# A change to a kernel

A Trainium2 kernel in raw Bass. Each change is traced through the code before it is run; then its result is given, and at the end why.

## The inputs

From the reference program:

~~~python
kernel_name = 'mk_adj_resnorm_d2_adj_r2_402dfb'
_drawn_inputs = setup_inputs
def setup_inputs(seed: int=0):
    np.random.seed(seed)
    _w = jnp.asarray
    def _rec_inputs():
        import jax
        import jax.numpy as jnp
        _gk = jax.random.key(seed)
        x = -0.0005207 + 1.001 * jax.random.normal(jax.random.fold_in(_gk, 1), (8192, 128), jnp.float32)
        _a = jax.random.bernoulli(jax.random.fold_in(_gk, 2), 0.000976562, (8192, 8192))
        _a = jnp.logical_or(_a, jnp.swapaxes(_a, -1, -2))
        _a = jnp.logical_or(_a, jnp.eye(8192, dtype=bool))
        _af = _a.astype(jnp.float32)
        _af = _af * jax.random.uniform(jax.random.fold_in(_gk, 3), (8192, 8192), jnp.float32, 0.05, 1)
        adj = _af
        return (x, adj)
    x, adj = _rec_inputs()
    def _L0_gnn_setup():
        import jax, jax.numpy as jnp
        import numpy as np
        N = 8192
        F_IN = 128
        F_OUT = 128
        key = jax.random.key(seed)
        k1, k2, k3, k4 = jax.random.split(key, 4)
        x = jax.random.normal(k1, (N, F_IN), dtype=jnp.float32)
        adj = jax.random.uniform(k2, (N, N), dtype=jnp.float32)
        bound = 1.0 / np.sqrt(2 * F_IN)
        W = jax.random.uniform(k3, (F_OUT, 2 * F_IN), minval=-bound, maxval=bound, dtype=jnp.float32)
        b = jax.random.uniform(k4, (F_OUT,), minval=-bound, maxval=bound, dtype=jnp.float32)
        return {'x': x, 'adj': adj, 'W': W, 'b': b}
    _L0_gnn_all = _L0_gnn_setup()
    _L0_gnn_in = {k: v for k, v in _L0_gnn_all.items() if k in ('W', 'b')}
    del _L0_gnn_all
    def _L1_gnn_setup():
        import jax, jax.numpy as jnp
        import numpy as np
        N = 4096
        IN_DIM = 128
        OUT_DIM = 128
        EDGE_P = 0.002
        key = jax.random.key(seed)
        k1, k2, k3, k4 = jax.random.split(key, 4)
        H = jax.random.normal(k1, (N, IN_DIM), dtype=jnp.float32)
        A = (jax.random.uniform(k2, (N, N)) < EDGE_P).astype(jnp.float32)
        limit = np.sqrt(6.0 / (IN_DIM + OUT_DIM)).astype(np.float32)
        W = jax.random.uniform(k3, (OUT_DIM, IN_DIM), minval=-limit, maxval=limit, dtype=jnp.float32)
        bound = 1.0 / np.sqrt(IN_DIM)
        b = jax.random.uniform(k4, (OUT_DIM,), minval=-bound, maxval=bound, dtype=jnp.float32)
        return {'H': H, 'A': A, 'W': W, 'b': b}
    _L1_gnn_all = _L1_gnn_setup()
    _L1_gnn_in = {k: v for k, v in _L1_gnn_all.items() if k in ('W', 'b')}
    del _L1_gnn_all
    return {'x': x, 'adj': adj, 'L0_gnn_W': _L0_gnn_in['W'], 'L0_gnn_b': _L0_gnn_in['b'], 'L1_gnn_W': _L1_gnn_in['W'], 'L1_gnn_b': _L1_gnn_in['b']}
def setup_inputs(seed=0):
    import zlib
    import numpy as np
    out = dict(_drawn_inputs(seed))
    spreads = {}
    factors = {}
    for name, (base, spread) in spreads.items():
        noise = np.random.default_rng([zlib.crc32(name.encode()), seed]).standard_normal(out[name].shape)
        drawn = base * np.exp(spread * noise) if base else spread * noise
        out[name] = jnp.asarray(drawn.astype(out[name].dtype))
    for name, factor in factors.items():
        out[name] = (out[name] * factor).astype(out[name].dtype)
    return out
~~~

## The kernel

This version passes the check below.

~~~python
import concourse.bass as bass
from concourse import mybir
from contextlib import ExitStack, nullcontext
P = 128
F = 128
MB = 512
KC = MB // P
SB = 4
RAW = 4
HALF = KC // 2
RING = 4
EPS = 1e-5
TINY = 1.2e-38
def two_layers(nc, tiles, x_t, w0_t, w1_t, b0, b1, eye, out):
    fp32, fp32r = mybir.dt.float32, mybir.dt.float32r
    ALU, ACT = mybir.AluOpType, mybir.ActivationFunctionType
    N = x_t.shape[1]
    NB = N // MB
    NS = NB // SB
    HALVES = 2 * NB
    XLOADS = RAW
    XCOLS = N // XLOADS
    LAST = F - 1
    ROWS1 = [(0, 0, 1), (0, 1, SB), (1, 0, 1), (1, 1, SB)] + [(s, 0, SB) for s in range(2, NS)]
    FIRST = HALVES // 2
    def row_tiles(s):
        return NB + SB * s
    def base1(s):
        return sum(SB * row_tiles(t) for t in range(s))
    def late_rows(s):
        return sum(SB * t for t in range(s))
    def row_halves(s):
        order = [(None, q) for q in range(FIRST)]
        order += [(u, q) for u in range(s) for q in range(2 * SB)]
        order += [(None, q) for q in range(FIRST, HALVES)]
        return [(k, u, q) for k, (u, q) in enumerate(order)]
    def column(q):
        return (q // 2 - SB) % NB
    def releases(s, r):
        return late_rows(s) + r * s + (SB * (s - 1) + r)
    PAIRS = [(0, 1), (1, NB // 2)]
    BASE2 = base1(NS)
    USUAL = dict(add=0, turn=1, low=3, fetch=4, norm=5, scale=7, g=8, round=9, split=10)
    EARLY = dict(add=0, turn=1, fetch=2, norm=2, low=3, g=4, scale=5, round=5, split=6)
    FINISH = dict(add=1, turn=2, relu=6, residual=7, scale=9)
    def pair_halves(first):
        order = [(0, q) for q in range(2 * SB)] + [(1, q) for q in range(2 * SB)]
        if first:
            order = order[:2 * SB - 2] + order[2 * SB:2 * SB + 2] + order[2 * SB - 2:2 * SB] + order[2 * SB + 2:]
        return [(k, row, q) for k, (row, q) in enumerate(order)]
    def finish_steps(first, k, pair):
        steps = []
        for name, after in FINISH.items():
            if first:
                if k == 2 * SB + 2 + after:
                    steps.append((name, 0))
            elif k % (2 * SB) == after % (2 * SB):
                steps.append((name, pair * 2 + k // (2 * SB) - 1 - after // (2 * SB)))
        return steps[::-1]
    LEFT0 = [name for name, after in FINISH.items() if 4 * SB <= 2 * SB + 2 + after and after < 2 * SB]
    LEFT_LAST = [name for name, after in FINISH.items() if after >= 2 * SB]
    def span(eng, lo, hi):
        return nullcontext(lo) if hi - lo == 1 else eng.Fori(lo, hi)
    x1_spill = nc.dram_tensor("x1_spill", (NB, P, KC * F), fp32, kind="Internal").ap()
    low_spill = nc.dram_tensor("low_spill", (NB, P, MB), fp32, kind="Internal").ap()
    out_v = out.rearrange("(i c p) f -> i p c f", c=KC, p=P)
    ctx = ExitStack()
    with ctx:
        def sb(name, shape, dt=fp32):
            return ctx.enter_context(nc.sbuf_tensor(name, shape, dt))
        def pb(name):
            return ctx.enter_context(nc.psum_tensor(name, [P, MB], fp32))
        def sem(name):
            return ctx.enter_context(nc.semaphore(name))
        z_hi = sb("z_hi", [P, NB, KC, F], fp32r)
        z_lo = sb("z_lo", [P, NB, KC, F], fp32r)
        g_hi = sb("g_hi", [P, NB, KC, F], fp32r)
        g_lo = sb("g_lo", [P, NB, KC, F], fp32r)
        raw = sb("raw", [P, RAW, KC * MB])
        a_hi = sb("a_hi", [P, RING, HALF, MB], fp32r)
        a_lo = sb("a_lo", [P, RING, HALF, MB], fp32r)
        acc_t = sb("acc_t", [P, MB])
        feat = sb("feat", [P, KC * F])
        x1 = sb("x1", [P, KC, F])
        h = sb("h", [P, KC, F])
        wide = sb("wide", [P, KC * F])
        low = sb("low", [P, MB])
        ws_t = sb("ws_t", [P, F])
        w1_sb = sb("w1_sb", [P, F])
        ident = sb("ident", [P, P])
        ident_r = sb("ident_r", [P, P], fp32r)
        averager = sb("averager", [P, P])
        not_last = sb("not_last", [P, 1])
        b1_bc = sb("b1_bc", [P, F])
        b0_col = sb("b0_col", [P, 1])
        b0_last = sb("b0_last", [P, 1])
        stats = sb("stats", [P, KC, 6])
        mean_var = sb("mean_var", [P, KC, 2])
        deg = sb("deg", [P, KC])
        deg_pos = sb("deg_pos", [P, KC])
        pow_in = sb("pow_in", [P, 2 * KC])
        pow_out = sb("pow_out", [P, 2 * KC])
        minus_half = sb("minus_half", [P, 2 * KC])
        dinv = sb("dinv", [P, NB * KC])
        wn_t = feat[:, 0:F]
        g_raw = wide[:, :].rearrange("p (c f) -> p c f", c=KC)
        x1_back = z_hi[:, :, :, :].bitcast(fp32)
        low_back = z_lo[:, :, :, :].bitcast(fp32).rearrange("p j c f -> p j (c f)")
        relu_v = feat[:, :].rearrange("p (c f) -> p c f", c=KC)
        acc0 = pb("acc0")
        acc1 = pb("acc1")
        acc2 = pb("acc2")
        ps_tr = pb("ps_tr")
        ps_hw = pb("ps_hw")
        ps_mean = pb("ps_mean")
        ps_late = [pb(f"ps_late{n}") for n in range(2)]
        ps_z = [*ps_late, ps_tr, ps_hw]
        tr_v = ps_tr[:, :].rearrange("p (c f) -> p c f", c=KC)
        hw_v = ps_hw[:, :].rearrange("p (c f) -> p c f", c=KC)
        s_const = sem("const_loaded")
        s_b0 = sem("b0_loaded")
        s_fill = sem("constants_filled")
        s_idr = sem("ident_r_ready")
        s_wnld = sem("wn_loaded")
        s_wn = sem("wn_shifted")
        s_w = sem("weights_shifted")
        s_raw = [sem(f"raw_loaded{n}") for n in range(RAW)]
        s_zp = sem("z_in_psum")
        s_zh = sem("z_hi_ready")
        s_z = sem("z_ready")
        s_hi = sem("a_hi_ready")
        s_lo = sem("a_lo_ready")
        s_used = sem("half_used")
        s_xt = sem("x_t_loaded")
        s_row = sem("layer0_row_done")
        s_ht = sem("h_t_ready")
        s_tr = sem("h_in_psum")
        s_h = sem("h_ready")
        s_stat = sem("stats_ready")
        s_rstd = sem("rstd_ready")
        s_dinv = sem("dinv_ready")
        s_x1 = sem("x1_ready")
        s_x1st = sem("x1_stored")
        s_hw = sem("hw_in_psum")
        s_gr = sem("g_raw_ready")
        s_gh = sem("g_hi_ready")
        s_g = sem("g_ready")
        s_lowown = sem("own_low_copied")
        s_lowsum = sem("late_low_summed")
        s_lateld = sem("late_low_loaded")
        s_latest = sem("late_low_stored")
        s_lowst = sem("low_stored")
        s_back = sem("x1_and_low_back")
        s_wmean = sem("w1_mean_in_psum")
        s_oa = sem("first_half_copied")
        s_ot = sem("acc_t_ready")
        s_relu = sem("relu_ready")
        s_y = sem("y_ready")
        s_x1free = sem("x1_free")
        s_lowfree = sem("low_free")
        s_yfree = sem("y_free")
        s_yst = sem("y_stored")
        s_dve = sem("dve_step")
        s_pool = sem("pool_step")
        s_apart = sem("wait_apart")
        block = ctx.enter_context(nc.Block())
        @block.sync
        def _(sp):
            def load_x(n):
                sp.dma_start(raw[:, n, 0:XCOLS], x_t[:, n * XCOLS:(n + 1) * XCOLS]).then_inc(s_raw[n], 16)
            sp.dma_start(wn_t, w0_t[F:2 * F, :]).then_inc(s_wnld, 16)
            load_x(0)
            sp.dma_start(ws_t[:, :], w0_t[0:F, :]).then_inc(s_const, 16)
            sp.dma_start(w1_sb[:, :], w1_t).then_inc(s_const, 16)
            sp.dma_start(ident[:, :], eye).then_inc(s_const, 16)
            sp.dma_start(b1_bc[:, :], b1.to_broadcast([P, F])).then_inc(s_const, 16)
            sp.dma_start(b0_col[:, :], b0).then_inc(s_const, 16)
            sp.dma_start(b0_last[:, :], b0[LAST:F, :].to_broadcast([P, 1])).then_inc(s_const, 16)
            for n in range(1, XLOADS):
                load_x(n)
            def load(used, n, tile):
                if not (isinstance(used, int) and used == 0):
                    sp.wait_ge(s_lo, 2 * used + 2 * (n - RAW) + 2)
                sp.dma_start(raw[:, n, :], tiles[bass.ds(tile, 1), :, :].rearrange("o p n -> p (o n)")
                             ).then_inc(s_raw[n], 16)
            for n in range(RAW):
                sp.wait_ge(s_zp, (n + 1) * (NB // XLOADS))
                load(0, n, n)
            with sp.Fori(1, SB * NB // RAW) as quad:
                for n in range(RAW):
                    load(quad * RAW, n, quad * RAW + n)
            for s in range(1, NS):
                with sp.Fori(0, SB) as r:
                    used = base1(s) + r * row_tiles(s)
                    row = SB * s + r
                    for k in range(0, row_tiles(s), RAW):
                        late = k // RAW - FIRST // 2 // RAW
                        if late < 0:
                            tile = row * NB + k
                        elif late < s:
                            tile = (SB * late + r) * NB + SB * s
                        else:
                            tile = row * NB + k - RAW * s
                        for n in range(RAW):
                            load(used + k, n, tile + n)
            for k, row, q in pair_halves(True)[::2]:
                used = BASE2 + k // 2
                load(used - used % RAW, used % RAW, row * NB + q // 2)
            with sp.Fori(2, NB) as row:
                for n in range(RAW):
                    load(BASE2 + SB * row, n, row * NB + n)
        @block.scalar
        def _(act):
            act.sem_inc(s_relu, 1)
            for j in range(NB):
                act.wait_ge(s_zp, j + 1)
                nc.scalar.activation(z_hi[:, j, :, 0:LAST],
                                     ps_z[j % len(ps_z)][:, :].rearrange("p (c f) -> p c f", c=KC)[:, :, 0:LAST],
                                     ACT.Copy).then_inc(s_zh, 1)
            act.wait_ge(s_const, 6 * 16)
            nc.scalar.activation(ident_r[:, :], ident[:, :], ACT.Copy).then_inc(s_idr, 1)
            def split(done, t, hh):
                if hh == 0:
                    act.wait_ge(s_raw[t % RAW], (16 // RAW) * done + 16 * (t // RAW + 2))
                q = 2 * done + 2 * t + hh
                if not (isinstance(q, int) and q < RING):
                    act.wait_ge(s_used, q - RING + 1)
                n = (2 * t + hh) % RING
                nc.scalar.activation(a_hi[:, n, :, :],
                                     raw[:, t % RAW, hh * HALF * MB:(hh + 1) * HALF * MB]
                                     .rearrange("p (c m) -> p c m", c=HALF), ACT.Copy).then_inc(s_hi, 1)
            def copy_first(used, row):
                act.wait_ge(s_used, used)
                if not (isinstance(row, int) and row == 0):
                    act.wait_ge(s_hw, row)
                nc.scalar.activation(acc_t[:, :], acc0[:, :], ACT.Identity, bias=b0_col[:, 0:1]
                                     ).then_inc(s_oa, 1)
            def fetch_h(row):
                act.wait_ge(s_tr, row + 1)
                nc.scalar.activation(deg[:, :], tr_v[:, :, LAST], ACT.Copy)
                nc.scalar.activation(h[:, :, 0:LAST], tr_v[:, :, 0:LAST], ACT.Copy).then_inc(s_h, 1)
            def round_g(row):
                act.wait_ge(s_gr, row + 1)
                nc.scalar.activation(g_hi[:, bass.ds(row, 1), :, :].rearrange("p o c f -> p (o c) f"),
                                     g_raw, ACT.Copy).then_inc(s_gh, 1)
            def layer0_steps(when, q, used, low_before, row):
                if q == when["low"] and low_before is not None:
                    act.wait_ge(s_used, used)
                    act.wait_ge(s_lowfree, low_before)
                    nc.scalar.activation(low[:, :], acc1[:, :], ACT.Copy).then_inc(s_lowown, 1)
                if q == when["fetch"]:
                    fetch_h(row)
                if q == when["round"]:
                    round_g(row)
            for s, lo, hi in ROWS1:
                with span(act, lo, hi) as r:
                    row = SB * s + r
                    used = base1(s) + r * row_tiles(s)
                    for k, u, q in row_halves(s):
                        split(used, k // 2, k % 2)
                        if u is None and s + lo > 0:
                            layer0_steps(USUAL, q, 2 * used,
                                         releases(s, r) if SB * s + lo > SB else None, row - 1)
                        if u is None and q == FIRST + 2:
                            copy_first(2 * used + FIRST, row)
            def relu(row):
                act.wait_ge(s_tr, NB + row + 1)
                act.wait_ge(s_stat, NB + row)
                for c in range(KC):
                    last = nc.scalar.activation(relu_v[:, c, :], tr_v[:, c, :], ACT.Relu,
                                                scale=dinv[:, bass.ds(row * KC + c, 1)])
                last.then_inc(s_relu, 1)
            for lo, hi in PAIRS:
                first = lo == 0
                with span(act, lo, hi) as pair:
                    for k, _, _ in pair_halves(first):
                        split(BASE2 + pair * 2 * SB, k // 2, k % 2)
                        if first:
                            layer0_steps(EARLY, k, 2 * BASE2, releases(NS, 0), NB - 1)
                        for name, row in finish_steps(first, k, pair):
                            if name == "relu":
                                relu(row)
                    if first and "relu" in LEFT0:
                        relu(0)
            relu(NB - 1)
        @block.vector
        def _(dve):
            dve.wait_ge(s_wnld, 16)
            nc.vector.tensor_scalar(wn_t[:, 0:LAST], wn_t[:, 0:LAST], wn_t[:, LAST:F], None, ALU.subtract
                                    ).then_inc(s_wn, 1)
            nc.vector.memset(z_hi[:, :, :, LAST:F].bitcast(fp32), 1.0)
            nc.vector.memset(z_lo[:, :, :, LAST:F].bitcast(fp32), 0.0)
            nc.vector.memset(h[:, :, LAST:F], 0.0)
            nc.vector.memset(averager[:, :], 1.0 / F)
            nc.vector.memset(minus_half[:, :], -0.5).then_inc(s_fill, 1)
            for j in range(NB):
                dve.wait_ge(s_zh, j + 1)
                nc.vector.tensor_tensor(z_lo[:, j, :, 0:LAST],
                                        ps_z[j % len(ps_z)][:, :].rearrange("p (c f) -> p c f", c=KC)[:, :, 0:LAST],
                                        z_hi[:, j, :, 0:LAST].bitcast(fp32), ALU.subtract).then_inc(s_z, 1)
            dve.wait_ge(s_const, 6 * 16)
            nc.vector.tensor_scalar(ws_t[:, 0:LAST], ws_t[:, 0:LAST], ws_t[:, LAST:F], None, ALU.subtract)
            nc.vector.tensor_scalar(not_last[:, :], ident[:, LAST:P], -1.0, 1.0, ALU.mult, ALU.add)
            nc.vector.tensor_scalar(b0_col[:, :], b0_col[:, :], b0_last[:, 0:1], None, ALU.subtract
                                    ).then_inc(s_dve, 1)
            dve.wait_ge(s_dve, 1)
            nc.vector.tensor_tensor(b0_col[:, :], b0_col[:, :], ident[:, LAST:P], ALU.add)
            nc.vector.memset(ws_t[:, LAST:F], 0.0).then_inc(s_dve, 1)
            dve.wait_ge(s_dve, 2)
            nc.vector.tensor_tensor(ws_t[:, 0:LAST], ws_t[:, 0:LAST], ident[:, 0:LAST], ALU.add
                                    ).then_inc(s_dve, 1)
            dve.wait_ge(s_dve, 3)
            nc.vector.tensor_scalar(ws_t[:, 0:LAST], ws_t[:, 0:LAST], ident[:, LAST:P], None, ALU.subtract)
            dve.wait_ge(s_wmean, 1)
            nc.vector.tensor_tensor(w1_sb[:, :], w1_sb[:, :], ps_mean[:, 0:F], ALU.subtract).then_inc(s_dve, 1)
            dve.wait_ge(s_dve, 4)
            nc.vector.tensor_scalar(w1_sb[:, :], w1_sb[:, :], not_last[:, 0:1], None, ALU.mult
                                    ).then_inc(s_w, 1)
            def split(done, t, hh):
                dve.wait_ge(s_hi, 2 * done + 2 * t + hh + 1)
                n = (2 * t + hh) % RING
                nc.vector.tensor_tensor(a_lo[:, n, :, :],
                                        raw[:, t % RAW, hh * HALF * MB:(hh + 1) * HALF * MB]
                                        .rearrange("p (c m) -> p c m", c=HALF),
                                        a_hi[:, n, :, :].bitcast(fp32), ALU.subtract).then_inc(s_lo, 1)
            START = 4
            def statistics(filled, count, step):
                dve.wait_ge(filled, count)
                for c in range(KC):
                    last = nc.vector.bn_stats(stats[:, c, :], h[:, c, :])
                last.then_inc(s_dve, 1)
                dve.wait_ge(s_dve, step)
                dve.sem_inc(s_apart, 1)
                for c in range(KC):
                    last = nc.vector.bn_aggr(mean_var[:, c, :], stats[:, c, :])
                last.then_inc(s_stat, 1)
            def normalise(dst, signal, count):
                dve.wait_ge(s_rstd, count)
                for c in range(KC):
                    last = nc.vector.tensor_scalar(dst[:, c, :], h[:, c, :], mean_var[:, c, 0:1],
                                                   pow_out[:, c:c + 1], ALU.subtract, ALU.mult)
                last.then_inc(signal, 1)
            def add_second(row):
                dve.wait_ge(s_row, row + 1)
                dve.wait_ge(s_oa, row + 1)
                nc.vector.tensor_tensor(acc_t[:, :], acc2[:, :], acc_t[:, :], ALU.add).then_inc(s_ht, 1)
            def norm_out(row):
                dve.wait_ge(s_x1free, row + 1)
                normalise(x1, s_x1, row + 1)
            def make_g(row):
                dve.wait_ge(s_hw, row + 1)
                dve.wait_ge(s_rstd, row + 1)
                for c in range(KC):
                    last = nc.vector.scalar_tensor_tensor(g_raw[:, c, :], hw_v[:, c, :], pow_out[:, c:c + 1],
                                                          b1_bc[:, :], ALU.mult, ALU.add)
                last.then_inc(s_dve, 1)
                dve.wait_ge(s_dve, 2 * row + START + 2)
                dve.wait_ge(s_dinv, row + 2)
                nc.vector.tensor_tensor(g_raw, g_raw,
                                        dinv[:, bass.ds(row * KC, KC)].unsqueeze(2).to_broadcast([P, KC, F]),
                                        ALU.mult).then_inc(s_gr, 1)
            def split_g(row):
                dve.wait_ge(s_gh, row + 1)
                nc.vector.tensor_tensor(
                    g_lo[:, bass.ds(row, 1), :, :].rearrange("p o c f -> p (o c) f"), g_raw,
                    g_hi[:, bass.ds(row, 1), :, :].rearrange("p o c f -> p (o c) f").bitcast(fp32),
                    ALU.subtract).then_inc(s_g, 1)
            def layer0_steps(when, q, row):
                if q == when["add"]:
                    add_second(row)
                if q == when["norm"]:
                    statistics(s_h, row + 1, 2 * row + START + 1)
                if q == when["scale"]:
                    norm_out(row)
                if q == when["g"]:
                    make_g(row)
                if q == when["split"]:
                    split_g(row)
            def sum_late(s, r, u, end):
                late = late_rows(s) + r * s + u
                dve.wait_ge(s_used, end)
                if s == 1:
                    dve.wait_ge(s_lowfree, releases(s, r) + 1)
                    nc.vector.tensor_copy(low[:, :], ps_late[u % 2][:, :]).then_inc(s_lowsum, 1)
                else:
                    dve.wait_ge(s_lateld, 16 * (late - SB + 1))
                    nc.vector.tensor_tensor(low[:, :], ps_late[u % 2][:, :], low[:, :], ALU.add
                                            ).then_inc(s_lowsum, 1)
            for s, lo, hi in ROWS1:
                with span(dve, lo, hi) as r:
                    row = SB * s + r
                    used = base1(s) + r * row_tiles(s)
                    for k, u, q in row_halves(s):
                        split(used, k // 2, k % 2)
                        if u is None and s + lo > 0:
                            layer0_steps(USUAL, q, row - 1)
                        if u is not None and u > 0 and q == 2:
                            sum_late(s, r, u - 1, 2 * used + FIRST + 2 * SB * u)
                        if s > 0 and u is None and q == FIRST + 2:
                            sum_late(s, r, s - 1, 2 * used + FIRST + 2 * SB * s)
            START2 = START + 2 * NB
            def add_low(bank, used, row):
                dve.wait_ge(s_used, used)
                dve.wait_ge(s_tr, NB + row)
                before = low[:, :].unsqueeze(1)
                if not (isinstance(row, int) and row == NB - 1):
                    before = low_back[:, bass.ds(row, 1), :]
                nc.vector.tensor_tensor(acc_t[:, :].unsqueeze(1), bank[:, :].unsqueeze(1), before, ALU.add
                                        ).then_inc(s_ot, 1)
            def residual(row):
                dve.wait_ge(s_relu, row + 2)
                from_x1 = x1[:, :, :]
                if not (isinstance(row, int) and row == NB - 1):
                    from_x1 = x1_back[:, bass.ds(row, 1), :, :].rearrange("p o c f -> p (o c) f")
                nc.vector.tensor_tensor(h[:, :, :], relu_v, from_x1, ALU.add).then_inc(s_dve, 1)
                statistics(s_dve, 2 * row + START2 + 1, 2 * row + START2 + 2)
            def finish(row):
                dve.wait_ge(s_yfree, row + 1)
                normalise(g_raw, s_y, NB + row + 1)
            for lo, hi in PAIRS:
                first = lo == 0
                with span(dve, lo, hi) as pair:
                    base = 2 * BASE2 + pair * 4 * SB
                    for k, _, _ in pair_halves(first):
                        split(BASE2 + pair * 2 * SB, k // 2, k % 2)
                        if first:
                            layer0_steps(EARLY, k, NB - 1)
                        for name, row in finish_steps(first, k, pair):
                            if name == "add":
                                if first:
                                    dve.wait_ge(s_back, 2 * 16 * (NB - 1))
                                bank = acc0 if first or k >= 2 * SB else acc1
                                add_low(bank, base + k - FINISH["add"], row)
                            if name == "residual":
                                residual(row)
                            if name == "scale":
                                finish(row)
                    if first and "residual" in LEFT0:
                        residual(0)
                    if first and "scale" in LEFT0:
                        finish(0)
            if "scale" in LEFT_LAST:
                finish(NB - 2)
            dve.wait_ge(s_lowown, NB - SB)
            add_low(acc1, 2 * BASE2 + 2 * SB * NB, NB - 1)
            residual(NB - 1)
            finish(NB - 1)
        @block.gpsimd
        def _(pool):
            for free in (s_dinv, s_x1free, s_lowfree, s_yfree):
                pool.sem_inc(free, 1)
            pool.wait_ge(s_fill, 1)
            def row_of(t, row):
                return t[bass.ds(row, 1), :, :].rearrange("o p n -> p (o n)")
            def powers1(row):
                pool.wait_ge(s_stat, row + 1)
                pool.sem_inc(s_apart, 1)
                nc.gpsimd.tensor_scalar(pow_in[:, 0:KC], mean_var[:, :, 1], EPS, None, ALU.add)
                nc.gpsimd.tensor_scalar(deg_pos[:, :], deg[:, :], 0.0, None, ALU.is_gt)
                nc.gpsimd.tensor_scalar(pow_in[:, KC:2 * KC], deg[:, :], TINY, None, ALU.max
                                        ).then_inc(s_pool, 1)
                pool.wait_ge(s_pool, row + 1)
                nc.gpsimd.tensor_tensor(pow_out[:, :], pow_in[:, :], minus_half[:, :], ALU.pow
                                        ).then_inc(s_rstd, 1)
                pool.wait_ge(s_rstd, row + 1)
                nc.gpsimd.tensor_tensor(dinv[:, bass.ds(row * KC, KC)], pow_out[:, KC:2 * KC], deg_pos[:, :],
                                        ALU.mult).then_inc(s_dinv, 1)
            def powers2(row):
                pool.wait_ge(s_stat, NB + row + 1)
                pool.sem_inc(s_apart, 1)
                nc.gpsimd.tensor_scalar(pow_in[:, 0:KC], mean_var[:, :, 1], EPS, None, ALU.add
                                        ).then_inc(s_pool, 1)
                pool.wait_ge(s_pool, NB + row + 1)
                nc.gpsimd.tensor_tensor(pow_out[:, 0:KC], pow_in[:, 0:KC], minus_half[:, 0:KC], ALU.pow
                                        ).then_inc(s_rstd, 1)
            def landed(stored, free, n):
                pool.wait_ge(stored, 16 * (n + 1))
                pool.sem_inc(free, 1)
            def store_x1(row):
                pool.wait_ge(s_x1, row + 1)
                pool.sem_inc(s_apart, 1)
                pool.dma_start(row_of(x1_spill, row), x1[:, :, :].rearrange("p c f -> p (c f)")
                               ).then_inc(s_x1st, 16)
            def load_xt(row):
                pool.wait_ge(s_g, row)
                pool.sem_inc(s_apart, 1)
                pool.dma_start(wide[:, :], x_t[:, bass.ds(row * MB, MB)]).then_inc(s_xt, 16)
            def store_own(row):
                pool.wait_ge(s_lowown, row - SB + 1)
                pool.sem_inc(s_apart, 1)
                pool.dma_start(row_of(low_spill, row), low[:, :]).then_inc(s_lowst, 16)
                landed(s_lowst, s_lowfree, row - SB)
            def late(s, r, u):
                n = late_rows(s) + r * s + u
                if s > 1:
                    pool.dma_start(low[:, :], row_of(low_spill, SB * u + r)).then_inc(s_lateld, 16)
                pool.wait_ge(s_lowsum, n + 1)
                pool.sem_inc(s_apart, 1)
                pool.dma_start(row_of(low_spill, SB * u + r), low[:, :]).then_inc(s_latest, 16)
                landed(s_latest, s_lowfree, n)
            def bring_back(columns, used):
                for n, j in enumerate(columns):
                    if j == NB - 1:
                        continue
                    pool.wait_ge(s_used, used + 2 * n + 2)
                    pool.dma_start(x1_back[:, j, :, :].rearrange("p c f -> p (c f)"), x1_spill[j, :, :]
                                   ).then_inc(s_back, 16)
                    pool.dma_start(low_back[:, j, :], low_spill[j, :, :]).then_inc(s_back, 16)
            for s, lo, hi in ROWS1[:-1] + [(NS - 1, 0, SB - 1), (NS - 1, SB - 1, SB)]:
                with span(pool, lo, hi) as r:
                    row = SB * s + r
                    bringing = lo == SB - 1 and s == NS - 1
                    used = 2 * base1(NS - 1) + 2 * (SB - 1) * row_tiles(NS - 1)
                    if s + lo > 0:
                        powers1(row - 1)
                        store_x1(row - 1)
                    if s * SB + lo > SB:
                        store_own(row - 1)
                    if s + lo > 0:
                        landed(s_x1st, s_x1free, row - 1)
                    load_xt(row)
                    if bringing:
                        bring_back([column(q) for q in range(0, 2 * SB, 2)], used)
                    for u in range(s):
                        late(s, r, u)
                    if bringing:
                        bring_back([column(q) for q in range(2 * SB, FIRST, 2)], used + 2 * SB)
                        bring_back([column(q) for q in range(FIRST, HALVES, 2)],
                                   used + FIRST + 2 * SB * (NS - 1))
            powers1(NB - 1)
            def store_y(row):
                pool.wait_ge(s_y, row + 1)
                pool.sem_inc(s_apart, 1)
                pool.dma_start(out_v[bass.ds(row, 1), :, :, :].rearrange("o p c f -> p (o c) f"), g_raw
                               ).then_inc(s_yst, 16)
            with pool.Fori(0, NB - 1) as row:
                powers2(row)
                store_y(row)
                landed(s_yst, s_yfree, row)
            powers2(NB - 1)
            store_y(NB - 1)
            landed(s_yst, s_yfree, NB - 1)
        @block.tensor
        def _(pe):
            pe.wait_ge(s_wn, 1)
            for j in range(NB):
                n = j // (NB // XLOADS)
                if j % (NB // XLOADS) == 0:
                    pe.wait_ge(s_raw[n], 16)
                if j >= len(ps_z):
                    pe.wait_ge(s_z, j - len(ps_z) + 1)
                for c in range(KC):
                    k0 = (j * KC + c) * P - n * XCOLS
                    last = nc.tensor.matmul(ps_z[j % len(ps_z)][:, c * F:(c + 1) * F], raw[:, n, k0:k0 + P], wn_t,
                                            start=True, stop=True)
                last.then_inc(s_zp, 1)
            pe.wait_ge(s_const, 6 * 16)
            pe.wait_ge(s_fill, 1)
            nc.tensor.matmul(ps_mean[:, 0:F], averager[:, :], w1_sb[:, :], start=True, stop=True
                             ).then_inc(s_wmean, 1)
            def high(acc, n, w, first):
                for c in range(HALF):
                    for k, part in enumerate((w[1], w[0])):
                        nc.tensor.matmul(acc[:, :], part[:, c, :], a_hi[:, n, c, :],
                                         start=first and c + k == 0, stop=False)
            def low_part(acc, n, w, final):
                for c in range(HALF):
                    last = nc.tensor.matmul(acc[:, :], w[0][:, c, :], a_lo[:, n, c, :], start=False,
                                            stop=final and c == HALF - 1)
                return last
            def chunks(hi, lo, j, hh):
                return [t[:, j, hh * HALF:(hh + 1) * HALF, :] for t in (hi, lo)]
            def add_x(row):
                pe.wait_ge(s_w, 1)
                pe.wait_ge(s_xt, 16 * (row + 1))
                nc.tensor.matmul(acc2[:, :], ws_t[:, :], wide[:, :], start=False, stop=True
                                 ).then_inc(s_row, 1)
            def transpose_h(row):
                pe.wait_ge(s_ht, row + 1)
                pe.wait_ge(s_dinv, row + 1)
                for c in range(KC):
                    last = nc.tensor.transpose(ps_tr[:, c * P:(c + 1) * P], acc_t[:, c * P:(c + 1) * P],
                                               ident[:, :])
                last.then_inc(s_tr, 1)
            def project_h(row):
                for c in range(KC):
                    last = nc.tensor.matmul(ps_hw[:, c * F:(c + 1) * F], acc_t[:, c * P:(c + 1) * P],
                                            w1_sb[:, :], start=True, stop=True)
                last.then_inc(s_hw, 1)
            def layer0_steps(when, q, row):
                if q == when["turn"]:
                    transpose_h(row)
                    project_h(row)
            for s, lo, hi in ROWS1:
                with span(pe, lo, hi) as r:
                    row = SB * s + r
                    used = 2 * base1(s) + 2 * row_tiles(s) * r
                    if s + lo == 0:
                        pe.wait_ge(s_z, NB)
                    for k, u, q in row_halves(s):
                        n = k % RING
                        if u is not None:
                            bank = ps_late[u % 2]
                            g = chunks(g_hi, g_lo, SB * (s - 1) + q // 2, q % 2)
                            if u == 0 and q == 0:
                                pe.wait_ge(s_g, SB * s)
                            if q == 0 and SB * s + lo > SB:
                                pe.wait_ge(s_lowsum, late_rows(s) + r * s + max(u - 1, 0))
                            pe.wait_ge(s_hi, used + k + 1)
                            high(bank, n, g, q == 0)
                            pe.wait_ge(s_lo, used + k + 1)
                            low_part(bank, n, g, q == 2 * SB - 1).then_inc(s_used, 1)
                            continue
                        j = column(q)
                        bank = acc0 if q < FIRST else acc2
                        final = q == HALVES - 1
                        if q == 0 and s + lo > 0:
                            pe.wait_ge(s_oa, row)
                        if q == FIRST and s + lo > 0:
                            pe.wait_ge(s_ht, row)
                        z = chunks(z_hi, z_lo, j, q % 2)
                        pe.wait_ge(s_hi, used + k + 1)
                        high(bank, n, z, q % FIRST == 0)
                        pe.wait_ge(s_lo, used + k + 1)
                        last = low_part(bank, n, z, q == FIRST - 1)
                        if j < SB * s:
                            if final:
                                add_x(row)
                            g = chunks(g_hi, g_lo, j, q % 2)
                            if j == 0 and q % 2 == 0:
                                pe.wait_ge(s_g, SB * s - 1)
                                pe.wait_ge(s_lowown, row - SB)
                            if j == SB * s - 1 and q % 2 == 0:
                                pe.wait_ge(s_g, SB * s)
                            high(acc1, n, g, j == 0 and q % 2 == 0)
                            last = low_part(acc1, n, g, j == SB * s - 1 and q % 2 == 1)
                        last.then_inc(s_used, 1)
                        if final and j >= SB * s:
                            add_x(row)
                        if s + lo > 0:
                            layer0_steps(USUAL, q, row - 1)
            def transpose_ag(row):
                pe.wait_ge(s_ot, row + 1)
                pe.wait_ge(s_relu, row + 1)
                for c in range(KC):
                    ps = ps_tr[:, c * P:(c + 1) * P]
                    nc.tensor.matmul(ps, acc_t[:, c * P:(c + 1) * P], ident[:, :], start=True, stop=False)
                    for g in (g_lo, g_hi):
                        last = nc.tensor.matmul(ps, ident_r[:, :],
                                                g[:, bass.ds(row, 1), c, :].rearrange("p o f -> p (o f)"),
                                                start=False, stop=g is g_hi)
                last.then_inc(s_tr, 1)
            for lo, hi in PAIRS:
                first = lo == 0
                with span(pe, lo, hi) as pair:
                    for k, second, q in pair_halves(first):
                        row = pair * 2 + second
                        bank = acc1 if second else acc0
                        half = 2 * BASE2 + pair * 4 * SB + k
                        if q == 0 and not first:
                            pe.wait_ge(s_ot, row - 1)
                        elif q == 0 and second:
                            pe.wait_ge(s_lowown, NB - SB)
                        elif q == 0:
                            pe.wait_ge(s_oa, NB)
                        if first and not second and q == 2 * SB - 2:
                            pe.wait_ge(s_g, NB)
                        g = chunks(g_hi, g_lo, NB - SB + q // 2, q % 2)
                        pe.wait_ge(s_hi, half + 1)
                        high(bank, k % RING, g, q == 0)
                        pe.wait_ge(s_lo, half + 1)
                        low_part(bank, k % RING, g, q == 2 * SB - 1).then_inc(s_used, 1)
                        if first:
                            layer0_steps(EARLY, k, NB - 1)
                        for name, row in finish_steps(first, k, pair):
                            if name == "turn":
                                transpose_ag(row)
            transpose_ag(NB - 1)
def kernel(x, adj, L0_gnn_W, L0_gnn_b, L1_gnn_W, L1_gnn_b):
    import numpy as np
    import concourse.bacc as bacc
    from concourse.bass_utils import run_bass_kernel_spmd
    x, adj, w0, w1, b0, b1 = (np.asarray(a) for a in (x, adj, L0_gnn_W, L1_gnn_W, L0_gnn_b, L1_gnn_b))
    n, nb = x.shape[0], x.shape[0] // MB
    tiles = adj.reshape(nb, MB, nb, KC, P).transpose(0, 2, 4, 3, 1)
    tiles = np.roll(tiles, SB, axis=1)
    arrays = {
        "tiles": np.ascontiguousarray(tiles).reshape(nb * nb, P, KC * MB),
        "x_t": np.ascontiguousarray(x.T),
        "w0_t": np.ascontiguousarray(w0.T),
        "w1_t": np.ascontiguousarray(w1.T),
        "b0": np.ascontiguousarray(b0.reshape(F, 1)),
        "b1": np.ascontiguousarray(b1.reshape(1, F)),
        "eye": np.eye(P, dtype=np.float32),
    }
    nc = bacc.Bacc("TRN2", target_bir_lowering=False, num_devices=1)
    fp32 = mybir.dt.float32
    args = [nc.dram_tensor(name, a.shape, fp32, kind="ExternalInput").ap() for name, a in arrays.items()]
    out = nc.dram_tensor("out", (n, F), fp32, kind="ExternalOutput").ap()
    two_layers(nc, *args, out)
    result = run_bass_kernel_spmd(nc, [arrays], core_ids=[0])
    return result.results[0]["out"]
~~~

## The check

Each version is built for the chip and then run in the instruction-level simulator with its race detector on. The run must end, and the outputs must be finite and agree with the reference within bounds. A version can fail by a data race, a semaphore race, a deadlock, NaN or inf, wrong values, a read of memory that it has not written, or a refusal by the build. The simulator fills memory that was never written with NaN and refuses most reads of bytes that still belong to an earlier tile.

## Change 1, to the kernel above

~~~diff
--- before.py
+++ after.py
@@ -42,7 +42,7 @@
     BASE2 = base1(NS)
     USUAL = dict(add=0, turn=1, low=3, fetch=4, norm=5, scale=7, g=8, round=9, split=10)
     EARLY = dict(add=0, turn=1, fetch=2, norm=2, low=3, g=4, scale=5, round=5, split=6)
-    FINISH = dict(add=1, turn=2, relu=6, residual=7, scale=9)
+    FINISH = dict(add=1, turn=4, relu=7, residual=8, scale=10)
     def pair_halves(first):
         order = [(0, q) for q in range(2 * SB)] + [(1, q) for q in range(2 * SB)]
         if first:
~~~

### Trace

1. The single hunk alters `FINISH`: `turn` 2 to 4, `relu` 6 to 7, `residual` 7 to 8, `scale` 9 to 10, with `add` kept at 1. It touches the layer-two placement of `transpose_ag` (ps_tr, s_tr), `relu` (feat, s_relu), `residual` (h, s_dve, s_stat) and `finish` (g_raw, s_y). It also feeds the derived lists `LEFT0` and `LEFT_LAST`.

2. Constants: SB=4, so 2*SB=8; NB=16, START2=36. `PAIRS = [(0, 1), (1, NB // 2)]` gives pair 0, then pairs 1..7. `LEFT0` requires 10+after >= 16 and after < 8. Formerly that selected relu (6) and residual (7); now it selects relu (7) only. `LEFT_LAST` requires after >= 8. Formerly it was scale (9); now it is residual (8) and scale (10).

3. First pair, where a step fires at k == 10+after: add(0) at k=11 and turn(0) at k=14. Relu 17, residual 18 and scale 20 lie outside 0..15. The order puts row 0's halves at k=0..5 and 8..9, so add's wait on base+10 covers acc0. ACT runs relu(0) through `if first and "relu" in LEFT0`. Residual(0) is no longer emitted after pair 0. Is row 0 lost? In pair 1 at k=0, residual's row is 1*2 + 0 - 1 - 8//8 = 0, so residual(0) is issued there, and scale(0) follows at k=2. Row 0 is kept.

4. Middle trips, pair 1: residual(0) k=0, add(1) k=1, scale(0) k=2, turn(1) k=4, relu(1) k=7, residual(1) k=8, add(2) k=9, scale(1) k=10, turn(2) k=12, relu(2) k=15. Residual(2) comes at k=0 of pair 2. The `s_dve` thresholds `2 * row + START2 + 1` and `+ 2` still meet two increments per row in row order: 37 and 38 for row 0, 39 and 40 for row 1.

5. Can relu(1) overwrite feat while residual(0) reads it? `act.wait_ge(s_stat, NB + row)` needs 17, which residual(0)'s last bn_aggr supplies, after that chain has waited on the h add's completion. That closes it. Can residual(1) overwrite h or mean_var before finish(0) has read them? Both are on the DVE, finish(0) at k=2 and residual(1) at k=8; residual(1) further waits on relu(1). That wait covers finish(0)'s reads: relu(1) waits for turn(1), which PE issues after its s_lo wait for the DVE's split k=4, issued behind finish(0). Powers2(1) waits for s_stat 18, produced by residual(1), behind finish(0)'s reads of pow_out.

6. Do PE, ACT and DVE cycle within a middle pair? PE at k=4 has already incremented s_used for half 4 before turn(1). Turn waits s_ot 2 (DVE add(1), k=1) and s_relu 2 (relu(0), after pair 0). ACT split k=7 needs half 4 used only, then relu(1) needs s_tr 18, given by that turn. DVE k=8 residual(1) waits s_relu 3, given at ACT k=7. No cycle. For acc_t, add(1) waits s_tr 17 from turn(0), and project_h(15) precedes in PE order. Bank reuse: row 2 into acc0 waits `s_ot` 1, and row 3 into acc1 waits 2. Closed.

7. Last trip, pair 7: residual at k=0 has row 14+0-1-1 = 12, and at k=8 row 14+1-1-1 = 13. Add at k=9 is row 14, turn(14) is k=12 and relu(14) is k=15. Residual(14) would fall at k=16, past the loop. Is it drained afterwards? The only post-loop line for row 14 is `if "scale" in LEFT_LAST: finish(NB - 2)`. There is no branch for `"residual" in LEFT_LAST`. The next residual call is `residual(NB - 1)`. So residual(14) is never issued.

8. Follow the counts. s_stat gets 16 from layer one and 14 from residual(0)..(13), making 30. On the DVE, finish(14) first waits `s_yfree` 15: the initial 1 plus 14 landed rows 0..13 meets it. Then `dve.wait_ge(s_rstd, count)` has count = 16+14+1 = 31. Pool's powers2(14) begins with `pool.wait_ge(s_stat, NB + row + 1)` = 31 and stays at 30, so s_rstd stays at 30.

9. Can another engine raise s_stat? Only `statistics` increments it, and its remaining call, residual(15), sits behind finish(14) in the DVE's stream. ACT's relu(15) also waits s_stat 31, and PE's transpose_ag(15) waits s_ot 16, from add_low(15) behind the same finish. DVE and Pool therefore wait on each other permanently, with ACT and PE behind them.

10. The steady-state shifts close, and no earlier access was found unordered. The missing residual(14) leaves s_stat one short on every schedule, before any wrong row could be stored. The forecast is a hang in the layer-two tail.

Verdict before the run: it deadlocks (chance of passing: 2 in 100).

### Result

The version deadlocked.

~~~text
DeadlockException: Deadlock detected!
simulate(): machine quiescent with 9 timeline(s) still parked — deadlock:
  Core 0: PL waits for DVE, DVE waits for PL.
  The program has branches, so an instruction said to be still to come may never run.
  Core 0: PL is stuck at I-4366 (EventSemaphore, just before kernel.py:471): stats_ready (Sem122) is 30 and must be >= 31. DVE I-3937 (BNStatsAggregate, kernel.py:335) would add 1, but comes 15 instructions after I-3917, where DVE is stuck.
  Core 0: DVE is stuck at I-3917 (TensorScalarPtr, kernel.py:340): rstd_ready (Sem123) is 30 and must be >= 31. PL I-4369 (TensorTensor, kernel.py:474) adds 1 on each pass of its loop, and PL is stuck in that loop at I-4366; 1 more instruction would add to it.
  Core 0: SP is stuck at I-7778 (EventSemaphore): barrier_Pool_Activation_PE_DVE_SP_release (Sem97) is 0 and must be >= 1. PL I-7781 (EventSemaphore) would add 4, but comes 20 instructions after I-4366, where PL is stuck.
  Core 0: ACT is stuck at I-2410 (EventSemaphore, just before kernel.py:270): h_in_psum (Sem120) is 31 and must be >= 32. PE I-7765 (Matmult, kernel.py:649) would add 1, but comes 12 instructions after I-7753, where PE is stuck.
  Core 0: PE is stuck at I-7753 (EventSemaphore, just before kernel.py:647): acc_t_ready (Sem139) is 15 and must be 
~~~

## Trying a fix

Step 7 found it. With `residual=8`, `residual(14)` falls past the last trip and has no drain, so `stats_ready` is 30 where PL needs 31, and `rstd_ready` is 30 where DVE needs 31. The repair must issue it before `finish(NB - 2)`, keeping the new placement.

~~~diff
--- before.py
+++ after.py
@@ -440,4 +440,6 @@
                     if first and "scale" in LEFT0:
                         finish(0)
+            if "residual" in LEFT_LAST:
+                residual(NB - 2)
             if "scale" in LEFT_LAST:
                 finish(NB - 2)
~~~

`relu(14)` at k=15 needs s_stat 30, already given, so s_relu reaches 16 and the drained `residual(14)` can start. Its s_dve counts are 65 and 66, following 64 from rows 0 to 13. It raises s_stat to 31, then `powers2(14)` frees `finish(14)`. Row 15 follows with 67, 68 and 32. The remaining risk is an ordering fault in the shifted steady state that the hang hid; the waits on s_stat, s_tr and s_ot appear to close those cases. Chance of passing: 94 in 100.

The patched version passed the check.

The pass confirms that the drained `residual(14)` ends the hang and exposes no second fault the check can see; the patched version was not run on a chip. It cures the fault, keeps every shifted offset and adds no wait beyond those inside the `residual` call itself; row 14's residual now runs after the loop, before its `finish`. The tails on ACT and PE have no such branch: `relu` or `turn` moved to 8 or more would lose row 14 in the same way.

## Why change 1 failed

The deciding rule comes from the code: a step whose offset reaches `2 * SB` = 8 is issued one row period late, so its last row needs a call after the loop. `LEFT_LAST` only lists such steps; each needs its own branch.

Before the change `residual=7` put row 14 at k=15 of the last trip, inside the loop, and `scale` was the one leftover step, with its branch in place.

A chip would hang too (not run): the Trainium skill's page on debugging hangs names unsatisfiable semaphore waits as a cause.

The trace in hindsight. Step 7 decided it by unrolling pair 7 and finding no branch for the leftover residual; step 8's counts follow from that, and the patched version passes with that one call added.

A false detail: step 6, "ACT split k=7 needs half 4 used only". By `act.wait_ge(s_used, q - RING + 1)` it needs 4 halves of the pair used, k=0 to 3, so the last is half 3 in that step's own numbering. Its finding of no cycle in the middle pairs survives, and the pass agrees with it.

Step 9's blocked parties are confirmed. The message shows ACT held in `relu` at its `h_in_psum` wait, which precedes the `s_stat` wait that the step names, and PE held on `acc_t_ready`.

To carry over. When a software-pipeline offset moves a step to or past the row period (here 8), list the steps that spill past the last trip and check that the tail issues each one, not only the step it already handles.
